# A change to a kernel

A Trainium2 kernel in Tile for eight cores. Each change is traced through the code before it is run; then its result is given, and at the end why.

## The inputs

From the reference program:

~~~python
kernel_name = 'mk_xattn_ffn_d1_seqx_r4_d8befa'
~~~

The reference program's inputs, by name, type and shape, before any split over the cores:

~~~text
x: bfloat16 [8, 256, 512]
ctx_2048: bfloat16 [8, 256, 512]
L0_xattn_time_decay: bfloat16 [512]
L0_xattn_time_first: bfloat16 [512]
L0_ffn_gate_w: bfloat16 [8, 512]
L0_ffn_w1: bfloat16 [8, 512, 2048]
L0_ffn_b1: bfloat16 [8, 2048]
L0_ffn_w2: bfloat16 [8, 2048, 512]
L0_ffn_b2: bfloat16 [8, 512]
~~~

## The kernel

This version passes the check below.

~~~python
import concourse.bass as bass
import concourse.tile as tile
from concourse import mybir
from concourse.masks import make_identity
from concourse.libnrt import get_dma_mask_from_physical, logical_to_physical_core_id, PhysicalAddress
F32 = mybir.dt.float32
BF16 = mybir.dt.bfloat16
F16 = mybir.dt.float16
U32 = mybir.dt.uint32
ACT = mybir.ActivationFunctionType
ALU = mybir.AluOpType
AX = mybir.AxisListType
EPS = 1e-5
UMAX = 75.0
SHIFT = 38.0
PRE = 4
W1_CHUNKS = [[(4, 4), (8, 4), (12, 4)]] * 2
TINY = 1e-12
N_ENG = 8
PIECES = [(0, 0, 256), (1, 256, 256), (0, 256, 256), (1, 0, 128), (1, 128, 128)]
AREAS = [(0, 0, 256, (0,)), (1, 256, 256, (1,)), (0, 256, 256, (2,)), (1, 0, 256, (3, 4))]
def input_shard_spec():
    m = ("core_a", "core_b", "hbm")
    return {"x": (m, None, None), "ctx_2048": (m, None, None)}
def _engines(mask, n):
    bits = [e for e in range(16) if mask >> e & 1][:n]
    assert len(bits) == n
    return sum(1 << e for e in bits)
class Pinned:
    def __init__(self, tc, eng):
        self.tc, self.eng = tc, eng
    def __getattr__(self, name):
        f = getattr(self.eng, name)
        return lambda *a, **k: self.tc.keep_in_program_order(f(*a, **k))
def kernel(tc, ins, outs):
    nc = tc.nc
    x, ctx = ins["x"], ins["ctx_2048"]
    td, tf = ins["L0_xattn_time_decay"], ins["L0_xattn_time_first"]
    gw, w1, b1 = ins["L0_ffn_gate_w"], ins["L0_ffn_w1"], ins["L0_ffn_b1"]
    w2, b2 = ins["L0_ffn_w2"], ins["L0_ffn_b2"]
    out = outs[0]
    with tc.sbuf_pool(name="sb", bufs=1) as sb, tc.sbuf_pool(name="wk", bufs=2) as wk:
        every = sb.tile([1, 8, 8], F32, name="every")
        gat = [sb.tile([128, 8, n], BF16, name=f"gat{i}") for i, (_, _, n, _) in enumerate(AREAS)]
        with tc.collective(
            replica_groups=[list(range(8))],
            shared_outs=[every[:], *[t[:] for t in gat]],
            sems=8,
        ) as cc:
            body(tc, nc, cc, sb, wk, every, gat, x, ctx, td, tf, gw, w1, b1, w2, b2, out)
def body(tc, nc, cc, sb, wk, every, gat, x, ctx, td, tf, gw, w1, b1, w2, b2, out):
    P = 128
    xt = sb.tile([P, 2, 512], BF16, name="xt")
    vt = sb.tile([P, 2, 512], BF16, name="vt")
    tdu = sb.tile([8, P], BF16, name="tdu")
    gwt = sb.tile([8, 512], BF16, name="gwt")
    b1t = sb.tile([P, P], BF16, name="b1t")
    pre = [sb.tile([P, 8, 4, 2 * P], BF16, name=f"pre{i}", tag=f"pre{i}") for i in range(2)]
    xv = x[0].rearrange("(p a) c -> p a c", p=P)
    nc.sync.dma_start(out=xt[:, 0], in_=xv[:, 0])
    nc.scalar.dma_start(out=xt[:, 1], in_=xv[:, 1])
    nc.scalar.preload_act_table_set("natural_log_exp_and_others")
    nc.sync.dma_start(out=tdu[0:4, :], in_=td.rearrange("(g p) -> g p", p=P))
    nc.scalar.dma_start(out=tdu[4:8, :], in_=tf.rearrange("(g p) -> g p", p=P))
    nc.sync.dma_start(out=vt[:], in_=ctx[0].rearrange("(p a) c -> p a c", p=P))
    nc.sync.dma_start(out=gwt[:], in_=gw[:, :])
    nc.sync.dma_start(out=b1t[:], in_=b1.rearrange("e (f p) -> (e f) p", p=P))
    def load_pre(i, e0, n):
        return nc.sync.dma_start(
            out=pre[i][:, e0 : e0 + n],
            in_=w1[e0 : e0 + n, :, i * 2 * P : (i + 1) * 2 * P].rearrange("e (kc p) f -> p e kc f", p=P),
        )
    for e in range(0, 8, 2):
        load_pre(0, e, 2)
    for e in range(0, 6, 2):
        load_pre(1, e, 2)
    V, S, G_, T = (Pinned(tc, e) for e in (nc.vector, nc.scalar, nc.gpsimd, nc.tensor))
    idb = sb.tile([P, P], BF16, name="idb")
    make_identity(nc, idb[:])
    b2r = sb.tile([P, 2, 512], BF16, name="b2r")
    G_.memset(b2r[:], 0.0)
    idh = sb.tile([P, P], F16, name="idh")
    V.tensor_copy(idh[:], idb[:])
    eps = sb.tile([P, 1], F32, name="eps")
    V.memset(eps[:], EPS)
    ones = sb.tile([P, P], BF16, name="ones")
    V.memset(ones[:], 1.0)
    h_tok = sb.tile([P, 2, 512], F32, name="h_tok")
    hnT = sb.tile([P, 4, 256], BF16, name="hnT")
    L = sb.tile([P, 2, 8], F32, name="L")
    b1T = sb.tile([P, P], F32, name="b1T")
    sel = sb.tile([1, 8], U32, name="sel")
    with tc.psum_pool(name="ps1", bufs=1) as ps1:
        AB = sb.tile([P, 4, 2, 130], BF16, name="AB")
        G_.memset(AB[:, :, 1, 0:1], TINY)
        st = sb.tile([P, 2, 6], F32, name="st")
        mv = sb.tile([P, 2, 2], F32, name="mv")
        rstd = sb.tile([P, 2], F32, name="rstd")
        xn = sb.tile([P, 2, 512], F16, name="xn")
        xT = ps1.tile([P, 4, 256], BF16, name="xT", tag="xT")
        vT = [ps1.tile([P, 2, 256], BF16, name=f"vT{i}", tag=t) for i, t in enumerate(("vT", "hK1"))]
        xS = sb.tile([P, 4, 256], BF16, name="xS")
        vS = sb.tile([P, 4, 256], BF16, name="vS")
        tdT = ps1.tile([P, 8], BF16, name="tdT", tag="hL")
        for a in range(2):
            for g in range(4):
                T.transpose(xT[:, g, a * P : (a + 1) * P], xt[:, a, g * P : (g + 1) * P], idb[:])
        T.transpose(tdT[:], tdu[:], idb[0:8, 0:8])
        def v_in(i):
            for g in range(2):
                for a in range(2):
                    c = (2 * i + g) * P
                    T.transpose(vT[i][:, g, a * P : (a + 1) * P], vt[:, a, c : c + P], idb[:])
        def norm(a, g):
            c = slice(g * 256, g * 256 + 256)
            V.tensor_scalar(
                xn[:, a, c], xt[:, a, c], mv[:, a, 0:1], rstd[:, a : a + 1], ALU.subtract, ALU.mult
            )
        kT = [ps1.tile([P, 256], F16, name=f"kT{g}", tag=f"kT{g}")[:] for g in range(2)]
        k23 = ps1.tile([P, 2, 256], F16, name="k23", tag="hK0")
        kT.extend((k23[:, 0], k23[:, 1]))
        def k_in(g, a):
            T.transpose(kT[g][:, a * P : (a + 1) * P], xn[:, a, g * P : (g + 1) * P], idh[:])
        par = sb.tile([P, 4], F32, name="par")
        eu = sb.tile([P, 4], F32, name="eu")
        ed = sb.tile([P, 4], F32, name="ed")
        dec = sb.tile([P, 4], F32, name="dec")
        dec2 = sb.tile([P, 4], F32, name="dec2")
        for a in range(2):
            V.bn_stats(st[:, a], xt[:, a])
            if a == 1:
                V.tensor_scalar(par[:], tdT[:, 4:8], -UMAX, UMAX, ALU.max, ALU.min)
                S.activation(dec[:], ed[:], ACT.Exp, scale=-1.0)
                S.activation(eu[:], par[:], ACT.Exp)
            V.bn_aggr(mv[:, a], st[:, a])
            S.activation(rstd[:, a : a + 1], mv[:, a, 1:2], ACT.Ln, bias=eps[:])
            S.activation(ed[:], tdT[:, 0:4], ACT.Exp) if a == 0 else S.activation(dec2[:], ed[:], ACT.Exp, scale=-2.0)
            S.activation(rstd[:, a : a + 1], rstd[:, a : a + 1], ACT.Exp, scale=-0.5)
        v_in(0)
        norm(0, 0)
        k_in(0, 0)
        k_in(1, 0)
        norm(0, 1)
        norm(1, 0)
        k_in(2, 0)
        k_in(3, 0)
        k_in(0, 1)
        k_in(1, 1)
        v_in(1)
        nmr = sb.tile([P, 1], F32, name="nmr")
        V.scalar_tensor_tensor(nmr[:], mv[:, 1, 0:1], -1.0, rstd[:, 1:2], ALU.mult, ALU.mult)
        V.tensor_copy(xS[:, 0:2], xT[:, 0:2])
        ru = sb.tile([P, 4], F32, name="ru")
        D = sb.tile([P, 4, P], BF16, name="D")
        DD = sb.tile([P, 4, P], BF16, name="DD")
        def diag(m, w, g, n):
            G_.affine_select(
                out=m[:, g : g + n], in_=w[:, g : g + n].unsqueeze(2).to_broadcast([P, n, P]),
                compare_op=ALU.is_equal, fill=0.0, base=0, pattern=[[0, n], [-1, P]], channel_multiplier=1,
            )
        diag(DD, dec, 0, 2)
        G_.tensor_scalar(ru[:], par[:], 0.0, None, ALU.max)
        diag(D, eu, 0, 2)
        diag(DD, dec, 2, 2)
        diag(D, eu, 2, 2)
        S.copy(vS[:, 0:2], vT[0][:])
        S.activation(
            xn[:, 1, 256:512], xt[:, 1, 256:512], ACT.Identity, bias=nmr[:], scale=rstd[:, 1:2]
        )
        yT = sb.tile([P, 4, 256], BF16, name="yT")
        gT = sb.tile([P, 4, 16], BF16, name="gT")
        st2 = sb.tile([P, 2, 2, 6], F32, name="st2")
        M = sb.tile([P, 4], F32, name="M")
        bia = sb.tile([P, 4], F32, name="bia")
        F1 = sb.tile([P, 4, 256], BF16, name="F1")
        t1 = sb.tile([P, 4, 256], BF16, name="t1")
        r = sb.tile([P, 4, 256], BF16, name="r")
        lden = sb.tile([P, 4, 256], F32, name="lden", tag="lden")
        def k_max(g):
            V.reduce_max(M[:, g : g + 1], kT[g], axis=AX.X, negate=True)
        def k_bias(g, n=1):
            V.scalar_tensor_tensor(
                bia[:, g : g + n], M[:, g : g + n], SHIFT, ru[:, g : g + n], ALU.add, ALU.subtract
            )
        def k_exp(g):
            S.activation(F1[:, g], kT[g], ACT.Exp, bias=bia[:, g : g + 1])
            G_.tensor_tensor(t1[:, g], F1[:, g], vS[:, g], ALU.mult)
        def pair(g, i, src):
            T.matmul(cP[g][:, i], DD[:, g], src[:, g, 0:P], start=True, stop=False)
            T.matmul(cP[g][:, i], idb[:], src[:, g, P : 2 * P], start=False, stop=True)
        def scan(g, i):
            V.tensor_tensor_scan(
                AB[:, g, i, 1 : P + 1], dec2[:, g : g + 1].to_broadcast([P, P]), cP[g][:, i], 0.0, ALU.mult, ALU.add
            )
        def ahead(dst, g, src):
            T.matmul(dst[:], D[:, g], src[:, g], start=True, stop=False)
            T.matmul(dst[:, P : 2 * P], idb[:], src[:, g, 0:P], start=False, stop=False)
        def rest(dst, g, i):
            T.matmul(dst[:, 0:P], idb[:], AB[:, g, i, 0:P], start=False, stop=False)
            T.matmul(dst[:, P : 2 * P], DD[:, g], AB[:, g, i, 0:P], start=False, stop=True)
        dn, nm = [None] * 4, [None] * 4
        def den0(g):
            dn[g] = ps1.tile([P, 256], F32, name=f"den{g}", tag=("hL", "hK1", "hK1", "hL")[g])
            ahead(dn[g], g, F1)
        def den1(g):
            rest(dn[g], g, 1)
            S.activation(lden[:, g], dn[g][:], ACT.Ln)
        def inv(g):
            S.activation(r[:, g], lden[:, g], ACT.Exp, scale=-1.0)
        def num0(g):
            nm[g] = ps1.tile([P, 256], F32, name=f"num{g}", tag=("m1", "vT")[g % 2])
            ahead(nm[g], g, t1)
        def num1(g):
            rest(nm[g], g, 0)
        def y(g):
            V.tensor_tensor(yT[:, g], nm[g][:], r[:, g], ALU.mult)
        def logit(src, g, first=False, last=False, halves=(0, 1)):
            for a in halves:
                T.matmul(
                    ST[:, a], src[:, g, a * P : (a + 1) * P], gT[:, g],
                    start=(first and a == 0), stop=(last and a == 1),
                )
        def h_add(g, halves=(0, 1)):
            for a in halves:
                T.matmul(
                    (hK, hX)[g // 2][a][:, g % 2 * P : (g % 2 + 1) * P],
                    yT[:, g, a * P : (a + 1) * P], idb[:], start=False, stop=(g % 2 == 1),
                )
        def x_part(i, a, tag):
            h = ps1.tile([P, 256], F32, name=f"h{i}{a}", tag=f"{tag}{a}")
            T.matmul(h[:], idb[:], xt[:, a, i * 256 : (i + 1) * 256], start=True, stop=False)
            return h
        def early(n, tag):
            e = ps1.tile([P, n], F32, name="early", tag=tag)
            T.matmul(e[:], idb[:], xt[:, 0, 0:n], start=True, stop=True)
        early(256, "hL")
        k_in(2, 1)
        k_in(3, 1)
        gP = ps1.tile([P, 4, 8], BF16, name="gP", tag="m1")
        for g in range(4):
            T.transpose(gP[:, g], gwt[:, g * P : (g + 1) * P], idb[0:8, 0:8])
        early(128, "hL")
        gTb = sb.tile([P, 4, 8], BF16, name="gTb")
        k_max(0)
        k_bias(0)
        k_max(1)
        k_bias(1)
        V.reduce_max(M[:, 2:4], k23[:], axis=AX.X, negate=True)
        k_bias(2, 2)
        cP = [ps1.tile([P, 2, P], F32, name=f"cP{g}", tag=f"kT{g}") for g in range(2)]
        k_exp(0)
        k_exp(1)
        S.copy(gTb[:], gP[:])
        S.copy(vS[:, 2:4], vT[1][:])
        k_exp(2)
        k_exp(3)
        gm = ps1.tile([P, 8], F32, name="gm", tag="m1")
        gmS = sb.tile([P, 1, 8], F32, name="gmS")
        g32 = sb.tile([P, 4, 8], F32, name="g32")
        pair(0, 1, F1)
        den0(0)
        pair(1, 1, F1)
        scan(0, 1)
        for g in range(4):
            T.matmul(gm[:], ones[:], gTb[:, g], start=(g == 0), stop=(g == 3))
        S.mul(gmS[:, 0], gm[:], 1.0 / 512)
        pair(0, 0, t1)
        scan(1, 1)
        den0(1)
        scan(0, 0)
        den1(0)
        pair(1, 0, t1)
        den1(1)
        G_.tensor_scalar(AB[:, :, 0, 0:1], vS[:, :, 0:1], TINY, None, ALU.mult)
        scan(1, 0)
        cP.extend(ps1.tile([P, 2, P], F32, name=f"cP{g}", tag=f"kT{g - 2}") for g in range(2, 4))
        pair(2, 1, F1)
        num0(0)
        num1(0)
        pair(3, 1, F1)
        scan(2, 1)
        inv(0)
        inv(1)
        num0(1)
        num1(1)
        scan(3, 1)
        den0(2)
        den1(2)
        pair(2, 0, t1)
        y(0)
        scan(2, 0)
        den0(3)
        den1(3)
        pair(3, 0, t1)
        inv(2)
        inv(3)
        y(1)
        scan(3, 0)
        G_.tensor_tensor(g32[:], gTb[:], gmS[:].to_broadcast([P, 4, 8]), ALU.subtract)
        G_.tensor_copy(gT[:, :, 0:8], g32[:])
        G_.tensor_tensor(gT[:, :, 8:16], g32[:], gT[:, :, 0:8], ALU.subtract)
        num0(2)
        num1(2)
        hK, hX = [x_part(0, 0, "hK"), x_part(0, 1, "hK")], []
        h_add(0)
        num0(3)
        num1(3)
        h_add(1)
        hX.extend(x_part(1, a, "kT") for a in range(2))
        S.copy(xS[:, 2:4], xT[:, 2:4])
        n3 = nm[3]
        V.bn_stats(st2[:, 0, 0], hK[0][:])
        y(2)
        ST = ps1.tile([P, 2, 16], F32, name="ST", tag="hL")
        for g in range(2):
            logit(xS, g, first=(g == 0))
            logit(yT, g)
        h_add(2)
        for a in range(2):
            c = slice(a * P, (a + 1) * P)
            V.tensor_tensor(yT[:, 3, c], n3[:, c], r[:, 3, c], ALU.mult)
            h_add(3, (a,))
        V.bn_stats(st2[:, 1, 0], hK[1][:])
        S.copy(h_tok[:, 0, 0:256], hK[0][:])
        for g in range(2, 4):
            logit(xS, g)
            logit(yT, g, last=(g == 3))
        for a in range(2):
            V.bn_stats(st2[:, a, 1], hX[a][:])
        warm = ps1.tile([P, 256], F32, name="warm", tag="xT")
        b1P = ps1.tile([P, P], BF16, name="b1P", tag="vT")
        T.transpose(b1P[:], b1t[:], idb[:])
        mv2 = sb.tile([P, 2, 2], F32, name="mv2")
        rs2 = sb.tile([P, 2], F32, name="rs2")
        stS = sb.tile([P, 2, 16], F32, name="stS")
        S.copy(stS[:], ST[:])
        S.copy(h_tok[:, 0, 256:512], hX[0][:])
        S.copy(b1T[:], b1P[:])
        Lr = sb.tile([P, 2, 8], F32, name="Lr")
        G_.tensor_tensor(Lr[:], stS[:, :, 0:8], stS[:, :, 8:16], ALU.add)
        for a in range(2):
            V.bn_aggr(mv2[:, a], st2[:, a])
        S.activation(rs2[:], mv2[:, :, 1], ACT.Ln, bias=eps[:])
        S.activation(rs2[:], rs2[:], ACT.Exp, scale=-0.5)
        ls = ps1.tile([1, 8], F32, name="ls", tag="m1")
        for a in range(2):
            T.matmul(ls[:], rs2[:, a : a + 1], Lr[:, a], start=(a == 0), stop=(a == 1))
        for a in range(2):
            G_.tensor_scalar(L[:, a], Lr[:, a], rs2[:, a : a + 1], None, ALU.mult)
        hn = sb.tile([P, 2, 512], BF16, name="hn")
        def hn_part(c):
            V.tensor_scalar(
                hn[:, 0, c * 256 : (c + 1) * 256], h_tok[:, 0, c * 256 : (c + 1) * 256], mv2[:, 0, 0:1], rs2[:, 0:1],
                ALU.subtract, ALU.mult,
            )
        nmr2 = sb.tile([P, 1], F32, name="nmr2")
        V.scalar_tensor_tensor(nmr2[:], mv2[:, 1, 0:1], -1.0, rs2[:, 1:2], ALU.mult, ALU.mult)
        mine = sb.tile([1, 8], F32, name="mine")
        sent = V.tensor_copy(mine[:], ls[:])
        tc.add_manual_dep(
            load_pre(1, 6, 2).ins, sent.ins.name,
            mybir.DependencyInfo(mybir.DependencyClass.Sync, mybir.DependencyReason.DATA),
            reason="the logits go first",
        )
        for c in range(2):
            hn_part(c)
            S.activation(
                hn[:, 1, c * 256 : (c + 1) * 256], (hK, hX)[c][1][:], ACT.Identity, bias=nmr2[:], scale=rs2[:, 1:2]
            )
        inc = cc.remote_dma_broadcast_einops(
            every[:], mine[:], remote_sem=cc.sems[0], repeat="R p f -> S p R f", local_sem=cc.sems[6]
        )
        cc.wait_inc(
            cc.sems[6], nc.gpsimd.remote_dma_broadcast_local_sem_inc,
            acquire_for_writing=[mine[:]], block_collective=True,
        )
        cc.wait_inc(cc.sems[0], inc, acquire=[every[:]])
        hnP = [ps1.tile([P, 2, 256], BF16, name=f"hnP{i}", tag=t) for i, t in enumerate(("vT", "m1"))]
        def touch(i, e, n=96):
            T.matmul(warm[:, 0:n], idb[:], pre[i][:, e, 0, 0:n], start=True, stop=True)
        for e in range(0, 8, 2):
            touch(0, e)
        for i in range(2):
            for a in range(2):
                for g in range(2):
                    c = (2 * i + g) * P
                    T.transpose(hnP[i][:, g, a * P : (a + 1) * P], hn[:, a, c : c + P], idb[:])
        for e in range(0, 6, 2):
            touch(1, e, 128)
        S.copy(hnT[:, 0:2], hnP[0][:])
        for c in range(2):
            S.copy(h_tok[:, 1, c * 256 : (c + 1) * 256], (hK, hX)[c][1][:])
        S.preload_act_table_set("gelu_apprx_tanh_and_others")
        tot = sb.tile([1, 8], F32, name="tot")
        V.reduce_sum(tot[:], every[:].rearrange("p s e -> p e s"), axis=AX.X)
        top = sb.tile([1, 8], F32, name="top")
        V.max(top[:], tot[:])
        V.max_index(sel[:], top[:], tot[:])
        V.tensor_copy(hnT[:, 2:4], hnP[1][:])
        w1s = [
            [sb.tile([P, 4, n * P], BF16, name=f"w1s{k}{c}") for c, (_, n) in enumerate(W1_CHUNKS[k])]
            for k in range(2)
        ]
        w2s = [sb.tile([P, 16, 512], BF16, name=f"w2s{k}") for k in range(2)]
        es, ep, ev = [], [], []
        def load_w1(k, c):
            f0, n = W1_CHUNKS[k][c]
            nc.sync.dma_start(
                out=w1s[k][c][:],
                in_=w1[bass.ds(es[k], 1), :, f0 * P : (f0 + n) * P].rearrange(
                    "o (kc p) f -> p (o kc) f", p=P
                ),
            )
        def load_w2(k, c):
            nc.sync.dma_start(
                out=w2s[k][:, c * 4 : (c + 1) * 4],
                in_=w2[bass.ds(es[k], 1), c * 512 : (c + 1) * 512, :].rearrange(
                    "o (f p) d -> p (o f) d", p=P
                ),
            )
        def experts(engine):
            _, v = nc.values_load_multi_w_load_instructions(
                sel[0:1, 0:2], engines=[engine], min_val=0, max_val=7,
                skip_runtime_bounds_check_because="max_index over 8 values is below 8",
            )
            return v
        es.extend(experts(mybir.EngineType.SP))
        for c in range(2):
            load_w1(0, c)
        for k in range(2):
            nc.sync.dma_start(out=b2r[0:P:32, k], in_=b2[bass.ds(es[k], 1), :].to_broadcast([4, 512]))
        load_w1(0, 2)
        for c in range(len(W1_CHUNKS[1])):
            load_w1(1, c)
        b2s = sb.tile([P, 2, 512], BF16, name="b2s")
        for c in range(4):
            load_w2(0, c)
        for c in range(4):
            load_w2(1, c)
        ev.extend(experts(mybir.EngineType.DVE))
        b1sel = sb.tile([P, 2, 16], F32, name="b1sel")
        for k in range(2):
            nc.vector.tensor_copy(b1sel[:, k], b1T[:, bass.ds(ev[k] * 16, 16)])
        dl = sb.tile([P, 2, 1], F32, name="dl")
        nc.vector.tensor_copy(dl[:], L[:, :, bass.ds(ev[0], 1)])
        nc.vector.tensor_tensor(dl[:], dl[:], L[:, :, bass.ds(ev[1], 1)], ALU.subtract)
        rw = sb.tile([P, 2, 2], F32, name="rw")
        G = [sb.tile([P, 16, 256], BF16, name=f"G{k}") for k in range(2)]
        SA = [sb.tile([P, 4, 4, 2, P], BF16, name=f"SA{k}") for k in range(2)]
        SB = [sb.tile([P, 4, 4, 2, 256], BF16, name=f"SB{k}", tag=f"pre{k}") for k in range(2)]
        acc = h_tok
        blocks = []
        tags = ("hK0", "hK1", "kT0", "kT1", "hL", "vT", "m1", "xT")
        def mm1(k, ft):
            n = len(blocks)
            ps = ps1.tile([P, 256], F32, name="hps", tag=tags[4 + n % 4 if n < 12 else (n - 12) % 8])
            blocks.append((k, ft))
            for kc in range(4):
                if ft < PRE:
                    w = pre[ft // 2][:, bass.ds(ep[k], 1), kc, ft % 2 * P : (ft % 2 + 1) * P].rearrange(
                        "p o f -> p (o f)"
                    )
                else:
                    c = max(i for i, (f0, _) in enumerate(W1_CHUNKS[k]) if f0 <= ft)
                    f = ft - W1_CHUNKS[k][c][0]
                    w = w1s[k][c][:, kc, f * P : (f + 1) * P]
                T.matmul(ps[:], w, hnT[:, kc], start=(kc == 0), stop=(kc == 3))
            nc.scalar.activation(
                G[k][:, ft], ps[:], ACT.Gelu_apprx_tanh, bias=b1sel[:, k, ft : ft + 1]
            )
        def A(k, a, i):
            return G[k].rearrange("p (c i j) t -> p c i j t", i=2, j=2)[:, :, i, :, a * P : (a + 1) * P]
        def B(k, i, c):
            return w2s[k].rearrange("p (c i j) d -> p c i j d", i=2, j=2)[:, :, i, :, c * 256 : (c + 1) * 256]
        def sa(k, i, eng, c=slice(0, 4)):
            x, y, op = (
                (A(k, 1, 0), A(k, 1, 1), ALU.add),
                (SA[k][:, 0], A(k, 0, 0), ALU.subtract),
                (A(k, 0, 0), A(k, 1, 0), ALU.subtract),
                (A(k, 0, 1), SA[k][:, 1], ALU.subtract),
            )[i - 1]
            eng.tensor_tensor(SA[k][:, i - 1, c], x[:, c], y[:, c], op)
        W = [w2s[k].rearrange("p (c i j) (h d) -> p c i h j d", i=2, j=2, h=2) for k in range(2)]
        def sums_b(k, c, steps=(0, 1, 2)):
            if 0 in steps:
                V.tensor_tensor(SB[k][:, 0:2, c], W[k][:, c, :, 1], W[k][:, c, 0], ALU.subtract)
            if 1 in steps:
                V.tensor_tensor(SB[k][:, 2, c], W[k][:, c, 1, 1], SB[k][:, 0, c], ALU.subtract)
            if 2 in steps:
                V.tensor_tensor(SB[k][:, 3, c], W[k][:, c, 1, 0], SB[k][:, 2, c], ALU.subtract)
        banks = {}
        free = list(tags[4:] + tags[:4])
        def pr(k, i):
            if (k, i) not in banks:
                free.append(free.pop(0))
                banks[k, i] = ps1.tile([P, 256], F32, name=f"pr{k}{i}", tag=free[-1])
            return banks[k, i]
        def prod(k, i, cs=range(4), cols=slice(0, 256), dst=None):
            dst = pr(k, i) if dst is None else dst
            l, r = {
                1: (A(k, 0, 0), B(k, 0, 0)),
                2: (A(k, 0, 1), B(k, 1, 0)),
                5: (SA[k][:, 0], SB[k][:, 0]),
                6: (SA[k][:, 1], SB[k][:, 2]),
                7: (SA[k][:, 2], SB[k][:, 1]),
                3: (SA[k][:, 3], B(k, 1, 1)),
                4: (A(k, 1, 1), SB[k][:, 3]),
            }[i]
            for c in cs:
                for f in range(2):
                    T.matmul(
                        dst[:], l[:, c, f], r[:, c, f, cols], start=(c == 0 and f == 0), stop=(c == 3 and f == 1)
                    )
        def part(a, c0, n=256):
            return acc[:, a, c0 : c0 + n]
        def add(k, src, a, c0, o=None):
            dst = part(a, c0, src.shape[-1])
            V.scalar_tensor_tensor(dst if o is None else o, src, rw[:, k, a : a + 1], dst, ALU.mult, ALU.add)
        def far(src, scale=None):
            t = wk.tile([P, 256], F32, name="far", tag="far", bufs=4)
            if scale is None:
                S.copy(t[:], src)
            else:
                S.activation(t[:], src, ACT.Copy, scale=scale)
            return t[:]
        def add_far(k, src, a, c0):
            G_.tensor_tensor(part(a, c0), part(a, c0), far(src, rw[:, k, a : a + 1]), ALU.add)
        p1 = [sb.tile([P, 256], F32, name=f"p1{k}") for k in range(2)]
        u2 = [sb.tile([P, 256], F32, name=f"u2{k}") for k in range(2)]
        u3 = [sb.tile([P, 256], F32, name=f"u3{k}") for k in range(2)]
        ov = out.rearrange("r (p a) c -> a p r c", a=2)
        o_area = [sb.tile([P, n], BF16, name=f"o{j}") for j, (_, _, n, _) in enumerate(AREAS)]
        def final(i, src):
            a, c0, n = PIECES[i]
            j = next(j for j, q in enumerate(AREAS) if i in q[3])
            a0, d0 = AREAS[j][1:3]
            o = o_area[j][:, c0 - a0 : c0 - a0 + n]
            add(1, src, a, c0, o)
            for arm in tc.SwitchCoreId([mybir.EngineType.Pool, mybir.EngineType.SP, mybir.EngineType.Activation]):
                rank = arm.logical % 8
                if rank == 0:
                    if i != AREAS[j][3][-1]:
                        continue
                    for q in AREAS[j][3]:
                        cc.wait_inc(cc.sems[1 + q], 7 * N_ENG, acquire=[gat[j][:]])
                    nc.scalar.dma_start(out=ov[a, :, 0, a0 : a0 + d0], in_=o_area[j][:])
                    nc.sync.dma_start(out=ov[a, :, 1:8, a0 : a0 + d0], in_=gat[j][:, 1:8])
                else:
                    me = int(arm) % 128
                    to = logical_to_physical_core_id(arm.logical - rank, arm.node_id_4, trn_type="TRN2")
                    pa = PhysicalAddress.from_phys(to, node_id=arm.node_id_4)
                    cc.remote_dma(
                        gat[j][:, rank, c0 - a0 : c0 - a0 + n],
                        o,
                        remote_sem=cc.sems[1 + i],
                        local_sem=cc.sems[7],
                        pid=pa.pnc,
                        routing_id=pa.rid,
                        dma_engine_mask=_engines(get_dma_mask_from_physical(me, to), N_ENG),
                    )
                    cc.wait_inc(cc.sems[7], N_ENG, acquire_for_writing=[o], block_collective=i == len(PIECES) - 1)
        ep.extend(experts(mybir.EngineType.PE))
        for i in range(2):
            for k in range(2):
                for ft in range(2 * i, 2 * i + 2):
                    mm1(k, ft)
        TH = sb.tile([P, 4, 2, P], BF16, name="TH")
        SW = sb.tile([P, 4, 2, 256], BF16, name="SW")
        cm = sb.tile([P, 4, 256], F32, name="cm", tag="lden")
        q1 = sb.tile([P, 256], F32, name="q1")
        v2, v3, v4 = (sb.tile([P, 256], F32, name=f"v{i}") for i in (2, 3, 4))
        hb = [[hnT[:, 2 * k : 2 * k + 2, j * P : (j + 1) * P] for j in range(2)] for k in range(2)]
        wa = [[w1s[0][0][:, 2 * k : 2 * k + 2, i * 256 : (i + 1) * 256] for k in range(2)] for i in range(2)]
        for i, x, y in ((0, hb[0][1], hb[0][0]), (2, hb[1][1], hb[0][1]), (1, hb[1][1], TH[:, 0]), (3, hb[1][0], TH[:, 1])):
            V.tensor_tensor(TH[:, i], x, y, ALU.subtract)
        for i, x, y, op in (
            (0, wa[1][0], wa[1][1], ALU.add),
            (1, SW[:, 0], wa[0][0], ALU.subtract),
            (2, wa[0][0], wa[1][0], ALU.subtract),
            (3, wa[0][1], SW[:, 1], ALU.subtract),
        ):
            V.tensor_tensor(SW[:, i], x, y, op)
        px = {}
        def xprod(i):
            l, r = {
                1: (wa[0][0], hb[0][0]),
                2: (wa[0][1], hb[1][0]),
                5: (SW[:, 0], TH[:, 0]),
                6: (SW[:, 1], TH[:, 1]),
                7: (SW[:, 2], TH[:, 2]),
                3: (SW[:, 3], hb[1][1]),
                4: (wa[1][1], TH[:, 3]),
            }[i]
            p = ps1.tile([P, 256], F32, name=f"px{i}", tag=tags[len(px) % 4])
            px[i] = p[:]
            for f in range(2):
                for kc in range(2):
                    c = slice(f * P, (f + 1) * P)
                    T.matmul(p[:, c], l[:, kc, c], r[:, kc], start=(kc == 0), stop=(kc == 1))
        def xsum(i, j, x, y):
            fb = "p (f t) -> p f t"
            V.tensor_tensor(
                cm[:, 2 * i : 2 * i + 2, j * P : (j + 1) * P], x.rearrange(fb, f=2), y[:].rearrange(fb, f=2), ALU.add
            )
        nc.scalar.activation(rw[:, 0, :], dl[:, :, 0], ACT.Tanh, scale=0.5)
        nc.scalar.activation(rw[:, 1, :], dl[:, :, 0], ACT.Tanh, scale=-0.5)
        V.tensor_scalar(rw[:], rw[:], 0.5, 0.5, ALU.mult, ALU.add)
        def late_gelu(f):
            nc.scalar.activation(G[0][:, 4 + f], cm[:, f], ACT.Gelu_apprx_tanh, bias=b1sel[:, 0, 4 + f : 5 + f])
        xprod(1)
        S.copy(q1[:], px[1])
        xprod(2)
        xsum(0, 0, px[2], q1)
        xprod(6)
        V.tensor_tensor(v2[:], px[6], q1[:], ALU.add)
        xprod(7)
        V.tensor_tensor(v3[:], px[7], v2[:], ALU.add)
        V.stream_shuffle(
            b2s.rearrange("p k c -> p (k c)").bitcast(U32), b2r.rearrange("p k c -> p (k c)").bitcast(U32), [0] * 32
        )
        mm1(0, 8)
        xprod(5)
        V.tensor_tensor(v4[:], px[5], v2[:], ALU.add)
        xsum(1, 1, px[5], v3)
        xprod(3)
        xsum(0, 1, px[3], v4)
        mm1(0, 9)
        xprod(4)
        xsum(1, 0, px[4], v3)
        for ft in range(10, 16):
            mm1(0, ft)
            if ft < 14:
                late_gelu(ft - 10)
        db2 = sb.tile([P, 512], BF16, name="db2")
        V.tensor_tensor(db2[:], b2s[:, 0], b2s[:, 1], ALU.subtract)
        for i in (1, 3, 2, 4):
            sa(0, i, G_, 0)
        G_.tensor_tensor(acc[:], acc[:], b2s[:, 1:2].to_broadcast([P, 2, 512]), ALU.add)
        for i in (1, 3, 2, 4):
            sa(0, i, G_, 2)
        for a in range(2):
            V.scalar_tensor_tensor(acc[:, a], db2[:], rw[:, 0, a : a + 1], acc[:, a], ALU.mult, ALU.add)
        for c in (1, 3):
            for i in (1, 3, 2, 4):
                sa(0, i, V, c)
        for i in (1, 3, 2, 4):
            sa(1, i, G_, 0)
        for ft in range(PRE, 16):
            mm1(1, ft)
            if ft % 4 == 3:
                for i in (1, 3, 2, 4):
                    sa(1, i, V if ft < 8 else G_, ft // 4)
                if ft == 7:
                    sums_b(0, 0, (0, 1))
        for c in range(1, 4):
            sums_b(0, c, (0,))
            sums_b(0, c - 1, (2,))
            sums_b(0, c, (1,))
        prod(0, 1, range(3))
        prod(0, 2, range(3))
        prod(0, 1, (3,))
        prod(0, 2, (3,))
        S.copy(p1[0][:], pr(0, 1)[:])
        add_far(0, pr(0, 1)[:], 0, 0)
        add_far(0, pr(0, 2)[:], 0, 0)
        sums_b(1, 0, (0,))
        sums_b(0, 3, (2,))
        sums_b(1, 0, (1,))
        prod(0, 5)
        add_far(0, pr(0, 5)[:], 0, 256)
        add_far(0, pr(0, 5)[:], 1, 256)
        prod(0, 6)
        V.tensor_tensor(u2[0][:], pr(0, 6)[:], p1[0][:], ALU.add)
        prod(0, 7)
        add_far(0, u2[0][:], 0, 256)
        sums_b(1, 1, (0,))
        sums_b(1, 0, (2,))
        sums_b(1, 1, (1,))
        V.tensor_tensor(u3[0][:], pr(0, 7)[:], u2[0][:], ALU.add)
        prod(0, 3)
        add_far(0, pr(0, 3)[:], 0, 256)
        prod(1, 1, range(3))
        prod(1, 2, range(3))
        sums_b(1, 2, (0,))
        sums_b(1, 1, (2,))
        sums_b(1, 2, (1,))
        prod(1, 1, (3,))
        prod(1, 2, (3,))
        S.copy(p1[1][:], pr(1, 1)[:])
        add_far(0, u3[0][:], 1, 256)
        add_far(0, u3[0][:], 1, 0)
        sums_b(1, 3, (0,))
        sums_b(1, 2, (2,))
        sums_b(1, 3, (1,))
        add(1, pr(1, 1)[:], 0, 0)
        final(0, pr(1, 2)[:])
        prod(1, 5)
        add(1, pr(1, 5)[:], 1, 256)
        add_far(1, pr(1, 5)[:], 0, 256)
        prod(1, 6)
        V.tensor_tensor(u2[1][:], pr(1, 6)[:], p1[1][:], ALU.add)
        add_far(1, u2[1][:], 1, 0)
        prod(1, 7)
        add(1, u2[1][:], 1, 256)
        final(1, pr(1, 7)[:])
        sums_b(1, 3, (2,))
        add(1, u2[1][:], 0, 256)
        prod(1, 3)
        final(2, pr(1, 3)[:])
        add(1, pr(1, 7)[:], 1, 0)
        prod(0, 4)
        add(0, pr(0, 4)[:], 1, 0)
        for i in range(2):
            free.append(free.pop(0))
            last = ps1.tile([P, P], F32, name=f"last{i}", tag=free[-1])
            prod(1, 4, cols=slice(i * P, (i + 1) * P), dst=last)
            final(3 + i, last[:])
~~~

## The check

Each version is built for the chip and then run in the instruction-level simulator with its race detector on. The run must end, and the outputs must be finite and agree with the reference within bounds. A version can fail by a data race, a semaphore race, a deadlock, NaN or inf, wrong values, a read of memory that it has not written, or a refusal by the build. The simulator fills memory that was never written with NaN and refuses most reads of bytes that still belong to an earlier tile. Tile gives a tile its slot at its first write; tiles of one tag take their slots in the order in which the code first writes them, while other ready work may be reordered; a deadlock over slots is found when the kernel is built. The race detector takes semaphore waits and drains, with what follows from them, as order. Queue order serves between TensorE's matmuls and transposes, except in the row-tile case below; on another engine it does not order a compute instruction's write after an earlier compute instruction's read, whatever the distance. It also counts as data races, when nothing orders them, two engines on one PSUM bank and 32-partition quadrant, reads included; two matmuls from different row tiles of one tiling mode into one bank and quadrant; and two Pool instructions in which different Q7 cores both read or both write the same 16 partitions, the cores being counted from each operand's start partition. A wait on an engine's compute instruction covers its earlier compute instructions. Most reads of SBUF or PSUM bytes last written under another tensor's name are refused, padding included.

## Change 1, to the kernel above

~~~diff
--- before.py
+++ after.py
@@ -185,12 +185,15 @@
         def k_exp(g):
             S.activation(F1[:, g], kT[g], ACT.Exp, bias=bia[:, g : g + 1])
             G_.tensor_tensor(t1[:, g], F1[:, g], vS[:, g], ALU.mult)
+        cP = {}
+        cT = {(0, 1): "kT0", (1, 1): "kT1", (0, 0): "vT", (1, 0): "kT0", (2, 1): "kT1", (3, 1): "hK0", (2, 0): "kT0", (3, 0): "kT1"}
         def pair(g, i, src):
-            T.matmul(cP[g][:, i], DD[:, g], src[:, g, 0:P], start=True, stop=False)
-            T.matmul(cP[g][:, i], idb[:], src[:, g, P : 2 * P], start=False, stop=True)
+            cP[g, i] = ps1.tile([P, P], F32, name=f"cP{g}{i}", tag=cT[g, i])
+            T.matmul(cP[g, i][:], DD[:, g], src[:, g, 0:P], start=True, stop=False)
+            T.matmul(cP[g, i][:], idb[:], src[:, g, P : 2 * P], start=False, stop=True)
         def scan(g, i):
             V.tensor_tensor_scan(
-                AB[:, g, i, 1 : P + 1], dec2[:, g : g + 1].to_broadcast([P, P]), cP[g][:, i], 0.0, ALU.mult, ALU.add
+                AB[:, g, i, 1 : P + 1], dec2[:, g : g + 1].to_broadcast([P, P]), cP[g, i][:], 0.0, ALU.mult, ALU.add
             )
         def ahead(dst, g, src):
             T.matmul(dst[:], D[:, g], src[:, g], start=True, stop=False)
@@ -246,49 +249,47 @@
         k_max(1)
         k_bias(1)
         V.reduce_max(M[:, 2:4], k23[:], axis=AX.X, negate=True)
-        k_bias(2, 2)
-        cP = [ps1.tile([P, 2, P], F32, name=f"cP{g}", tag=f"kT{g}") for g in range(2)]
         k_exp(0)
         k_exp(1)
         S.copy(gTb[:], gP[:])
         S.copy(vS[:, 2:4], vT[1][:])
+        G_.tensor_scalar(AB[:, :, 0, 0:1], vS[:, :, 0:1], TINY, None, ALU.mult)
         k_exp(2)
         k_exp(3)
         gm = ps1.tile([P, 8], F32, name="gm", tag="m1")
         gmS = sb.tile([P, 1, 8], F32, name="gmS")
         g32 = sb.tile([P, 4, 8], F32, name="g32")
         pair(0, 1, F1)
+        scan(0, 1)
+        k_bias(2, 2)
         den0(0)
         pair(1, 1, F1)
-        scan(0, 1)
+        scan(1, 1)
+        pair(0, 0, t1)
+        scan(0, 0)
         for g in range(4):
             T.matmul(gm[:], ones[:], gTb[:, g], start=(g == 0), stop=(g == 3))
         S.mul(gmS[:, 0], gm[:], 1.0 / 512)
-        pair(0, 0, t1)
-        scan(1, 1)
+        den1(0)
         den0(1)
-        scan(0, 0)
-        den1(0)
         pair(1, 0, t1)
         den1(1)
-        G_.tensor_scalar(AB[:, :, 0, 0:1], vS[:, :, 0:1], TINY, None, ALU.mult)
         scan(1, 0)
-        cP.extend(ps1.tile([P, 2, P], F32, name=f"cP{g}", tag=f"kT{g - 2}") for g in range(2, 4))
+        num0(0)
         pair(2, 1, F1)
-        num0(0)
         num1(0)
-        pair(3, 1, F1)
         scan(2, 1)
         inv(0)
         inv(1)
+        pair(3, 1, F1)
+        scan(3, 1)
         num0(1)
         num1(1)
-        scan(3, 1)
-        den0(2)
-        den1(2)
         pair(2, 0, t1)
         y(0)
         scan(2, 0)
+        den0(2)
+        den1(2)
         den0(3)
         den1(3)
         pair(3, 0, t1)
@@ -309,8 +310,8 @@
         hX.extend(x_part(1, a, "kT") for a in range(2))
         S.copy(xS[:, 2:4], xT[:, 2:4])
         n3 = nm[3]
+        y(2)
         V.bn_stats(st2[:, 0, 0], hK[0][:])
-        y(2)
         ST = ps1.tile([P, 2, 16], F32, name="ST", tag="hL")
         for g in range(2):
             logit(xS, g, first=(g == 0))
~~~

### Trace

1. The diff, hunk by hunk.
 - Hunk 1: `cP` becomes a dict. `pair` allocates a one-group tile `[P, P]` F32 under `cT[g, i]` (tags kT0, kT1, vT, hK0), and `scan` reads `cP[g, i][:]`.
 - Hunk 2: both old `cP` allocations go. `k_bias(2, 2)` moves below `scan(0, 1)`. The Pool write of `AB[:, :, 0, 0:1]` moves up above `k_exp(2)`. The pair, scan, den and num calls are reordered.
 - Hunk 3: `y(2)` goes ahead of `V.bn_stats(st2[:, 0, 0], hK[0][:])`.

2. Tag kT0: does any first write precede a needed read of the prior tile? The order is `kT[0]`, then cP01, cP10, cP20, then `hX[0]`. `kT[0]` ends at `k_exp(0)`. `scan(0, 1)` stands before `pair(1, 0, t1)`, `scan(1, 0)` before `pair(2, 0, t1)`, and `scan(2, 0)` before `hX.extend`. No cycle.

3. Tag kT1: `kT[1]`, cP11, cP21, cP30, `hX[1]`. `k_exp(1)` precedes `pair(1, 1, F1)`, `scan(1, 1)` precedes `pair(2, 1, F1)`, `scan(2, 1)` precedes `pair(3, 0, t1)`, and `scan(3, 0)` precedes `hX.extend`. No cycle.

4. Tag vT: `vT[0]` is last read by `S.copy(vS[:, 0:2], vT[0][:])`, then comes cP00, read by `scan(0, 0)`, then num1 at `num0(1)`, read by `y(1)`, then num3. In order. Tag hK0: `k23` is last read by `k_exp(3)`, ahead of `pair(3, 1, F1)`. `scan(3, 1)` precedes `x_part(0, 0, "hK")`. In order.

5. Tags m1, hL and hK1: `gm` is read by `S.mul(gmS[:, 0], gm[:], 1.0 / 512)` before `num0(0)` takes m1. `y(0)` precedes `num0(2)`. On hL, `den1(0)` precedes `den0(3)`. On hK1, `S.copy(vS[:, 2:4], vT[1][:])` precedes `den0(1)`, and `den1(1)` precedes `den0(2)`. Each new tile is 512 bytes per partition, under one 2 KiB bank, and adds no tag. No slot deadlock and no space refusal follows.

6. Accumulation: each new cP holds one group, with `start=True` on its first matmul and `stop=True` on its second. No other group is open in its bank. The Trainium skill's PSUM page says such a first matmul clears the bits of its bank and quadrants, so giving each group its own tile is safe here.

7. Are the scans complete before the matmuls that read `AB`? `den1(0)` reads `AB[:, 0, 1, 0:P]` after `scan(0, 1)`. `den1(1)` follows `scan(1, 1)`, and `den1(2)` follows `scan(2, 1)`. `den1(3)` follows `scan(3, 1)`. `num1(0)` follows `scan(0, 0)`, and `num1(1)` follows `scan(1, 0)`. `num1(2)` and `num1(3)` stand after `scan(2, 0)` and `scan(3, 0)`. Column 0 for i=1 comes from the memset; for i=0 it comes from the moved Pool write, whose `vS` halves are both written by then. It is SBUF to SBUF, legal on Pool. Closed.

8. Who writes `bia` before `k_exp` reads it? `bia` is `[P, 4]` F32. `k_bias(0)` writes column 0 and `k_bias(1)` column 1. The sole writer of columns 2 and 3 is `k_bias(2, 2)`, through `bia[:, g : g + n]` with g=2, n=2. The program order is now `k_exp(2)`, `k_exp(3)`, `pair(0, 1, F1)`, `scan(0, 1)`, `k_bias(2, 2)`.

9. `k_exp(2)` issues `S.activation(F1[:, g], kT[g], ACT.Exp, bias=bia[:, g : g + 1])` with g=2, so it reads `bia[:, 2:3]`. Could the later write be taken as its producer? Dependencies follow the order in which the code states accesses, so the write is a write after a read: `k_bias(2, 2)` must wait for the activations. `bia` is a tile of its own name in a `bufs=1` pool, with no earlier writer of those columns. The read therefore meets never-written bytes, filled with NaN, on every schedule. `k_exp(3)` does the same with column 3.

10. Is a deadlock made by that wait? `k_exp(2)` depends on `k23` and ACT order, nothing on `scan(0, 1)` or `k_bias(2, 2)`. No cycle. Had the read passed unremarked, `F1[:, 2]` would be NaN, then `t1`, den2, `yT` and the output.

11. Hunk 3: `y(2)` reads `nm[2]` and `r[:, 2]`, both made earlier by `num1(2)` and `inv(2)`. `bn_stats` still follows `h_add(0)` and `h_add(1)`. Closed.

12. Ranking: one certain fault, the read of `bia[:, 2:4]` before its only writer. Slots, banks and the remaining order close. The build is expected to go through, and the run to fail at `k_exp(2)` on unwritten SBUF, with NaN as the consequence of that read.

Verdict before the run: it reads memory that it has not written, or goes out of bounds (chance of passing: 2 in 100).

### Result

The version read memory that it had not written, or went out of bounds.

~~~text
concourse.bass_interp.WorkerFailure: Worker process crashed during simulation: 1 (exit code 1), 2 (exit code 1), 3 (exit code 1), 4 (exit code 1), 5 (exit code 1), 7 (exit code 1), 8 (exit code 1)
Worker 1 raised RuntimeError: Attempt to read data for sbuf tensor bia_227 (id: 48) accessed memory that's uninitialized
(The other workers' errors are in this exception's `raised`, and on stderr.)
~~~

## Trying a fix

Steps 8 and 9 found it: worker 1's uninitialized read of `bia_227` (id 48) is `k_exp(2)` reading `bia` before `k_bias(2, 2)`. That call must precede `k_exp(2)`. Directly after its `reduce_max`, it also serves `k_exp(3)`; everything else in the change stays.

~~~diff
--- before.py
+++ after.py
@@ -250,4 +250,5 @@
         k_bias(1)
         V.reduce_max(M[:, 2:4], k23[:], axis=AX.X, negate=True)
+        k_bias(2, 2)
         k_exp(0)
         k_exp(1)
@@ -262,5 +263,4 @@
         pair(0, 1, F1)
         scan(0, 1)
-        k_bias(2, 2)
         den0(0)
         pair(1, 1, F1)
~~~

`k_bias(2, 2)` now writes `bia[:, 2:4]` before both activations read it, and its inputs `M[:, 2:4]` and `ru` already exist. No tile or byte is added. The remaining risk is an ordering fault that the early crash hid in the one-group `cP` tiles. On each of their four tags the last read precedes the next first write, and each scan precedes its `AB` readers, so a pass is likely. Chance of passing: 93 in 100.

The patched version passed the check.

The pass confirms that `bia` is written before its readers and that the new slots build. The patch cures the fault and was not run on a chip. It gives up only the move of `k_bias(2, 2)` below `scan(0, 1)`; a line just above `k_exp(2)` would serve too. The cause's "is `k_exp(2)` reading" goes past the message, which prints no instruction: likely. Hunk 3 was not tested alone.

## Why change 1 failed

Dependencies follow the order in which the code states the accesses, so a write stated after a read waits for it and supplies nothing. Before the change, `k_bias(2, 2)` stood ahead of every `k_exp`, which protected the biases. A chip would be harmed too (not run): the Trainium skill's ScalarE page gives `func(scale * in + bias)`, so the exponent would take whatever bytes those columns held.

The trace in hindsight. The forecast before the run was right. Step 8 found the order and step 9 decided the case; both hold. The message confirms the tensor and the kind of fault.

Step 12 places the failure at `k_exp(2)`; the message prints neither the instruction nor the column, so that stays likely.

The patched version keeps the slot tags and the order of pairs and scans that steps 2 to 7 followed. Its pass settles those doubts for the check, and no second fault showed behind the first.

To carry over. When a reordering moves a call that writes a tile or part of one, list every reader meant to take the value it writes and check that each still stands after the write in program order, since a write stated after such a reader becomes a write after a read and supplies that reader with nothing.
